# A change to a kernel

A Trainium2 kernel in raw Bass. Each change is traced through the code before it is run; then its result is given, and at the end why.

## The inputs

The reference program's inputs, by name, type and shape:

~~~text
L0_attn_x: float32 [4, 1024, 128]
L0_attn_Wqkv_w: float32 [384, 128]
L0_attn_Wqkv_b: float32 [384]
L0_attn_gn_w: float32 [128]
L0_attn_gn_b: float32 [128]
L0_attn_out_w: float32 [128, 128]
L0_attn_out_b: float32 [128]
L0_ffn_router_w: float32 [16, 128]
L0_ffn_bias: float32 [16]
L0_ffn_gate_w: float32 [16, 128, 128]
L0_ffn_up_w: float32 [16, 128, 128]
L0_ffn_down_w: float32 [16, 128, 128]
L0_ffn_sh_gate_w: float32 [128, 256]
L0_ffn_sh_up_w: float32 [128, 256]
L0_ffn_sh_down_w: float32 [256, 128]
~~~

## The kernel

This version passes the check below. Parts that the changes do not touch are left out, as marked.

~~~python
from contextlib import ExitStack
import concourse.bass as bass
from concourse import mybir
F32 = mybir.dt.float32
F32R = mybir.dt.float32r
U32 = mybir.dt.uint32
ALU = mybir.AluOpType
ACT = mybir.ActivationFunctionType
AX = mybir.AxisListType
P = 128
HEAD = 4
EPS = 1e-5
GROUPS, PER_GROUP = 4, 4
TOP_GROUPS, TOP_K = 2, 4
ROUTED_SCALE = 2.5
SHARED = 2
BLOCK = 512
TILES = BLOCK // P
NEAR_ZERO = 2.0 ** -24
def macaron_kernel(nc, x, Wqkv_w, Wqkv_b, gn_w, gn_b, out_w, out_b, router_w, bias,
                   gate_w, up_w, down_w, sh_gate_w, sh_up_w, sh_down_w, out):
    BATCH, SEQ, D = x.shape
    E = router_w.shape[0]
    UNITS = SHARED + E
    PAIR = 2 * UNITS
    BT = SEQ // P
    NBLK = BATCH * SEQ // BLOCK
    STEPS = 2 * NBLK
    PAIRS = STEPS // 2
    LAST = PAIRS - 1
    ATT0, ATT1 = 2, BATCH + 2
    LAG = 4
    TS = 2
    SLOTS = 4
    ESEM = 4
    CSEM = 2
    AHEAD = 10
    ROUTE_OPS = 27
    CONSTS = 12
    IDENT_AT = 4
    ATT_OPS = 20
# ... lines 42 to 45 left out
    with ctx:
        def sb(name, shape, dt=F32):
            return ctx.enter_context(nc.sbuf_tensor(name, shape, dt))
        def pb(name):
            return ctx.enter_context(nc.psum_tensor(name, [P, 512], F32))
        def sem(name):
            return ctx.enter_context(nc.semaphore(name))
        X = sb("X", [P, BATCH * BT, P])
        W_in = sb("W_in", [P, UNITS, 3, P])
        W_hi = sb("W_hi", [P, UNITS, 3, P], F32R)
        W_lo = sb("W_lo", [P, UNITS, 3, P], F32R)
        XT = sb("XT", [P, BLOCK])
        XT_hi = sb("XT_hi", [P, 2, BLOCK], F32R)
        XT_lo = sb("XT_lo", [P, 2, BLOCK], F32R)
        S = sb("S", [P, 2, BLOCK])
        T = sb("T", [P, TS, BLOCK])
        A = sb("A", [P, SLOTS, BLOCK])
        A_hi = sb("A_hi", [P, SLOTS, BLOCK], F32R)
        A_lo = sb("A_lo", [P, SLOTS, BLOCK], F32R)
        CB = sb("CB", [P, E, BLOCK])
        YT = sb("YT", [P, BLOCK])
        bst = sb("bst", [P, TILES, 6])
        parts = sb("parts", [P, 5, TILES])
        nmean = sb("nmean", [P, TILES])
        vareps = sb("vareps", [P, TILES])
        rstd = sb("rstd", [P, TILES])
        shift = sb("shift", [P, TILES])
        XN = sb("XN", [P, TILES, P])
        lg = sb("lg", [P, TILES, E])
        near = sb("near", [P, TILES, E])
        sil = sb("sil", [P, TILES, E])
        rcl = sb("rcl", [P, TILES, E])
        score = sb("score", [P, TILES, E])
        sel = sb("sel", [P, TILES, E])
        hi2 = sb("hi2", [P, TILES * GROUPS, 2])
        lo2 = sb("lo2", [P, TILES * GROUPS, 2])
        top1 = sb("top1", [P, TILES * GROUPS])
# ... lines 83 to 99 left out
        CT = sb("CT", [E * TILES, P])
# ... lines 101 to 104 left out
        before = sb("before", [P, TILES, GROUPS, GROUPS])
# ... lines 106 to 109 left out
        RT = sb("RT", [P, E])
# ... lines 111 to 129 left out
        XA = sb("XA", [P, BT, P + 1])
        XAT = sb("XAT", [P, BT, P])
        GS = sb("GS", [P, P + 1])
# ... lines 133 to 140 left out
        AT = sb("AT", [P, P + 1])
# ... lines 142 to 160 left out
        yP = pb("yP")
        prepP = pb("prepP")
        backP = pb("backP")
        attP = pb("attP")
        combT = nc.dram_tensor("combT", [STEPS, E, BLOCK], F32, kind="Internal").ap()
        x_first, x_rest = sem("x_first"), sem("x_rest")
        w_in = [sem(f"w_in{i}") for i in range(1 + E // ESEM)]
        router_in, small_in = sem("router_in"), sem("small_in")
        const_seq = sem("const_seq")
        w_hi_done, w_lo_done, w_lo_late = sem("w_hi_done"), sem("w_lo_done"), sem("w_lo_late")
        setup_psum, setup_sb = sem("setup_psum"), sem("setup_sb")
        gate_done, up_done, down_done = sem("gate_done"), sem("up_done"), sem("down_done")
        silu_done, mul_done = sem("silu_done"), sem("mul_done")
        gate_weighted = sem("gate_weighted")
        high_done, low_done = sem("high_done"), sem("low_done")
        y_copied, y_back, x_updated = sem("y_copied"), sem("y_back"), sem("x_updated")
        stats_seq, rstd_ready, xn_ready = sem("stats_seq"), sem("rstd_ready"), sem("xn_ready")
        xt_done, xt_hi_ready, xt_lo_ready = sem("xt_done"), sem("xt_hi_ready"), sem("xt_lo_ready")
        xt_ready = sem("xt_ready")
        logits_done, silu_route, route_seq = sem("logits_done"), sem("silu_route"), sem("route_seq")
        norm_seq = sem("norm_seq")
        z_ready, row_added = sem("z_ready"), sem("row_added")
        ct_done, ct_ready, ct_stored = sem("ct_done"), sem("ct_ready"), sem("ct_stored")
        cb_in = [sem(f"cb_in{i}") for i in range(E // CSEM)]
        stored = sem("stored")
        att_seq = sem("att_seq")
        att_pow = sem("att_pow")
        att_pe = sem("att_pe")
        att_act = sem("att_act")
        xa_ready = sem("xa_ready")
        attended = sem("attended")
        block = ctx.enter_context(nc.Block())
        def gate_left(step, w):
            if w < SHARED:
                return silu_done, UNITS * step + w + 1
            return gate_weighted, E * step + w - SHARED + 1
        @block.sync
        def _(sp):
# ... lines 199 to 227 left out
            def spread_weights(t, first):
                sp.wait_ge(ct_ready, t + 1)
                sp.dma_start(combT[bass.ds(t, 1)].rearrange("o e (j p) -> (o e j) p", p=P),
                             CT[:, :]).then_inc(ct_stored, 16)
                sp.wait_ge(ct_stored, 16 * (t + 1))
                for g in range(E // CSEM):
                    if not first:
                        sp.wait_ge(gate_weighted, E * (t - 1) + (g + 1) * CSEM)
                    src = combT[bass.ds(t, 1), g * CSEM:(g + 1) * CSEM, :]
                    sp.dma_start(CB[:, g * CSEM:(g + 1) * CSEM, :],
                                 src.broadcast_to([P, CSEM, BLOCK])).then_inc(cb_in[g], 16)
            def store(t):
                sp.wait_ge(x_updated, t + 1)
                blk = t - NBLK
                dst = out_v[bass.ds(blk // 2, 1), bass.ds(blk % 2, 1)]
                sp.dma_start(dst.rearrange("b h p j d -> (b h p) j d"),
                             X[:, bass.ds(blk * TILES, TILES), :]).then_inc(stored, 16)
# ... lines 245 to 252 left out
        @block.gpsimd
        def _(pool):
            def split_low(unit):
                pool.wait_ge(w_hi_done, unit + 1)
                pool.tensor_tensor(W_lo[:, unit, :, :], W_in[:, unit, :, :],
                                   W_hi[:, unit, :, :].bitcast(F32),
                                   ALU.subtract).then_inc(w_lo_done, 1)
            def split_activations(n, slot):
                pool.wait_ge(high_done, n + 1)
                pool.tensor_tensor(A_lo[:, slot, :], A[:, slot, :], A_hi[:, slot, :].bitcast(F32),
                                   ALU.subtract).then_inc(low_done, 1)
            def step_rstd(t):
                pool.wait_ge(stats_seq, 4 * (t + 1))
                pool.tensor_tensor(rstd[:, :], vareps[:, :], half[:, 0:TILES],
                                   ALU.pow).then_inc(rstd_ready, 1)
                pool.wait_ge(rstd_ready, 2 * t + 1)
                pool.tensor_tensor(shift[:, :], nmean[:, :], rstd[:, :], ALU.mult).then_inc(rstd_ready, 1)
            def next_low(t, q):
                pool.wait_ge(xt_hi_ready, t + 1)
                pool.tensor_tensor(XT_lo[:, q, :], XT[:, :], XT_hi[:, q, :].bitcast(F32),
                                   ALU.subtract).then_inc(xt_lo_ready, 1)
            pool.memset(ident[:, :], 0.0).then_inc(const_seq, 1)
            pool.memset(half[:, :], -0.5).then_inc(const_seq, 1)
            pool.memset(ones[:, :], 1.0).then_inc(const_seq, 1)
            pool.wait_ge(const_seq, 3)
            pool.affine_select(out=ident[:, :], in_=ident[:, :], compare_op=ALU.not_equal, fill=1.0,
                               base=0, pattern=[[-1, P]], channel_multiplier=1).then_inc(const_seq, 1)
            step_rstd(0)
            pool.memset(before[:, :, :, :], 1.0).then_inc(const_seq, 1)
            pool.memset(XA[:, :, :], 1.0).then_inc(const_seq, 1)
            pool.memset(blk1[:, :], 1.0).then_inc(const_seq, 1)
# ... lines 284 to 295 left out
            pool.affine_select(out=heads, in_=heads, compare_op=ALU.is_ge, fill=0.0, base=HEAD - 1,
                               pattern=[[HEAD, P // HEAD], [0, HEAD]],
                               channel_multiplier=-1).then_inc(const_seq, 1)
            def pair(p, first, attention, last):
                n = PAIR * p
                for u in range(PAIR):
                    w, s = u % UNITS, u // UNITS
                    early = first and s == 0
                    if early and w == 1:
                        step_rstd(1)
                    if w == 13 and not last:
                        step_rstd(2 * p + s + 2)
                    if w == (7 if early else 1) and not (last and s == 1):
                        next_low(2 * p + s + 1, (s + 1) % 2)
                    if attention and u == 3:
                        pool.wait_ge(att_seq, ATT_OPS * (p - ATT0) + 4)
                        pool.tensor_tensor(arstd[:, :], avar[:, :], half[:, :],
                                           ALU.pow).then_inc(att_pow, 1)
                        pool.wait_ge(att_pow, 3 * (p - ATT0) + 1)
                        pool.tensor_tensor(ashift[:, :], anmean[:, :], arstd[:, :],
                                           ALU.mult).then_inc(att_pow, 1)
                    if attention and u == 27:
                        pool.wait_ge(att_seq, ATT_OPS * (p - ATT0) + 15)
                        pool.tensor_tensor(grstd[:, :], gvar[:, :], half[:, 0:1],
                                           ALU.pow).then_inc(att_pow, 1)
                    if not (first and u == 0):
                        split_activations(n + u - 1, (u - 1) % SLOTS)
            for unit in range(AHEAD):
# ... lines 324 to 334 left out
        def _(pe):
            def product(dst, hi_w, lo_w, hi_x, lo_x, start, stop):
                pe.matmul(dst, hi_w, hi_x, start=start, stop=False)
                pe.matmul(dst, lo_w, hi_x, start=False, stop=False)
                return pe.matmul(dst, hi_w, lo_x, start=False, stop=stop)
            def down(n, u, t):
                w = u % UNITS
                if w == 0 and not (isinstance(t, int) and t == 0):
                    pe.wait_ge(y_copied, t)
                pe.wait_ge(low_done, n + u + 1)
                product(yP[:, :], W_hi[:, w, 2, :], W_lo[:, w, 2, :], A_hi[:, u % SLOTS, :],
                        A_lo[:, u % SLOTS, :], w == 0, w == UNITS - 1).then_inc(down_done, 1)
            def transpose_back(t):
                pe.wait_ge(y_copied, t + 1)
                for j in range(TILES):
                    mm = pe.transpose(backP[:, j * P:(j + 1) * P], YT[:, j * P:(j + 1) * P], ident[:, :])
                mm.then_inc(y_back, 1)
            def transpose_next(t):
                pe.wait_ge(xn_ready, 2 * (t + 1))
                if not (isinstance(t, int) and t == 0):
                    pe.wait_ge(ct_ready, t)
                for j in range(TILES):
                    mm = pe.transpose(prepP[:, j * P:(j + 1) * P], XN[:, j, :], ident[:, :])
                mm.then_inc(xt_done, 1)
            def logits(t):
                pe.wait_ge(xt_ready, t + 1)
                for j in range(TILES):
                    mm = pe.matmul(prepP[:, j * E:(j + 1) * E], XT[:, j * P:(j + 1) * P], RT[:, :],
                                   start=True, stop=True)
                mm.then_inc(logits_done, 1)
            def transpose_weights(t):
                pe.wait_ge(route_seq, ROUTE_OPS * (t + 1))
                pe.transpose(prepP[:, 0:P], comb[:, :], ident[:, :]).then_inc(ct_done, 1)
            def attention_stage(u, b):
                v = ATT_OPS * b
                if u == 9:
                    pe.wait_ge(xa_ready, b + 1)
                    for j in range(BT):
                        mm = pe.matmul(attP[:, 0:P + 1], XA[:, j, 0:P], XA[:, j, :],
                                       start=(j == 0), stop=(j == BT - 1))
                    mm.then_inc(att_pe, 1)
                if u in (9, 12):
                    g = (u - 9) // 3
                    if g == 0:
                        pe.wait_ge(x_updated, 2 * (b + ATT0))
                    else:
                        pe.wait_ge(att_act, 6 * b + 2)
                    for j in range(TILES):
                        mm = pe.transpose(backP[:, j * P:(j + 1) * P], XA[:, g * TILES + j, 0:P], ident[:, :])
                    mm.then_inc(att_pe, 1)
                if u == 13:
                    pe.wait_ge(att_act, 6 * b + 1)
                    pe.wait_ge(att_seq, v + 5)
                    pe.matmul(attP[:, 0:P], GS[:, 0:P], WvT[:, :], start=True, stop=True)
                    pe.matmul(attP[:, P:2 * P], s_row[:, :], WvT[:, :], start=True, stop=True)
                    pe.matmul(attP[:, 2 * P:3 * P], s_row[:, :], ident[:, :],
                              start=True, stop=True).then_inc(att_pe, 1)
                if u == 16:
                    pe.wait_ge(att_seq, v + 8)
                    pe.matmul(attP[:, 0:P], WkT[:, :], P1[:, :], start=True, stop=True).then_inc(att_pe, 1)
                if u == 18:
                    pe.wait_ge(att_seq, v + 10)
                    pe.matmul(attP[:, 0:P + 1], Mm[:, :], Wq[:, :], start=True, stop=True)
                    pe.matmul(attP[:, 2 * P:3 * P], Wq[:, 0:P], Mm[:, :],
                              start=True, stop=True).then_inc(att_pe, 1)
                if u == 20:
                    pe.wait_ge(att_act, 6 * b + 5)
                    pe.matmul(attP[:, 0:P + 1], Am[:, :], Gc[:, :], start=True, stop=True).then_inc(att_pe, 1)
                if u == 23:
                    pe.wait_ge(att_seq, v + 12)
                    pe.matmul(attP[:, 2 * P:2 * P + 1], blkm[:, :], chmean[:, :],
                              start=True, stop=True).then_inc(att_pe, 1)
                if u == 26:
                    pe.wait_ge(att_seq, v + 14)
                    pe.matmul(attP[:, 3 * P:3 * P + 1], blkm[:, :], dev2[:, :],
                              start=True, stop=True).then_inc(att_pe, 1)
                if u == 31:
                    pe.wait_ge(att_seq, v + 19)
                    pe.matmul(attP[:, 0:P], ATs[:, :], WoT[:, :], start=True, stop=True)
                    pe.matmul(attP[:, P:2 * P], zb[:, :], WoT[:, :], start=True, stop=True).then_inc(att_pe, 1)
                if u == 34:
                    pe.wait_ge(att_act, 6 * b + 6)
                    pe.wait_ge(att_seq, v + 20)
                    pe.wait_ge(x_updated, 2 * (b + ATT0) + 1)
                    for g, bank in enumerate((attP, backP)):
                        for j in range(TILES):
                            mm = pe.matmul(bank[:, j * P:(j + 1) * P], XAT[:, g * TILES + j, :], Bm[:, :],
                                           start=True, stop=True)
                        mm.then_inc(att_pe, 1)
            def pair(p, first, attention, last, after=False):
                n, t0 = PAIR * p, 2 * p
                for u in range(PAIR + (LAG if last else 0)):
                    w, s = u % UNITS, u // UNITS
                    if u < PAIR:
                        if first and u < UNITS:
                            if u < AHEAD:
                                pe.wait_ge(w_lo_done, u + 1)
                            else:
                                pe.wait_ge(w_lo_late, u + 1 - AHEAD)
                        if w == 0:
                            pe.wait_ge(xt_lo_ready, t0 + s + 1)
                        left = gate_left(t0 + (u - 2) // UNITS, (u - 2) % UNITS)
                        for i, (dst, done, left) in enumerate(((gateP[u % 2], gate_done, left),
                                                               (upP[u % 2], up_done, (mul_done, n + u - 1)))):
                            if not (first and u < 2):
                                pe.wait_ge(*left)
                            product(dst[:, :], W_hi[:, w, i, :], W_lo[:, w, i, :], XT_hi[:, s, :],
                                    XT_lo[:, s, :], True, True).then_inc(done, 1)
                    if not (first and u < LAG):
                        down(n, u - LAG, t0 + (u - LAG) // UNITS)
                    if w == 6 and not (first and s == 0):
                        if attention and s == 1:
                            pe.wait_ge(att_act, 6 * (p - ATT0) + 3)
                        if s == 0 and after:
                            pe.wait_ge(attended, 2 * (p - ATT0 + 1))
                        transpose_back(t0 + s - 1)
                    if first and u == 1:
                        transpose_weights(0)
                    if first and u == 6:
                        pe.wait_ge(small_in, 16 * 10)
                        for i, matrix in enumerate((Wk_in, Wv_in, Wo_in)):
                            mm = pe.transpose(attP[:, i * P:(i + 1) * P], matrix[:, :], ident[:, :])
                        mm.then_inc(setup_psum, 1)
                    early = first and s == 0
                    if early and w == 5:
                        transpose_next(1)
                    if not (last and s >= 1):
                        if w == (7 if early else 1):
                            logits(t0 + s + 1)
                        if w == (16 if early else 11):
                            transpose_weights(t0 + s + 1)
                    if w == 17 and not last:
                        transpose_next(t0 + s + 2)
                    if attention:
                        attention_stage(u, p - ATT0)
            pe.wait_ge(const_seq, IDENT_AT)
            pe.wait_ge(router_in, 32)
            pe.transpose(attP[:, 3 * P:3 * P + E], R_in[:, :], ident[0:E, 0:E]).then_inc(setup_psum, 1)
            transpose_next(0)
            pe.wait_ge(setup_sb, 1)
            logits(0)
            pair(0, True, False, False)
# ... lines 477 to 484 left out
        @block.scalar
        def _(act):
            def split_high(unit):
                if unit == 0:
                    act.wait_ge(w_in[0], 48)
                if unit >= SHARED and (unit - SHARED) % ESEM == 0:
                    act.wait_ge(w_in[1 + (unit - SHARED) // ESEM], 48)
                act.copy(W_hi[:, unit, :, :], W_in[:, unit, :, :]).then_inc(w_hi_done, 1)
            def copy_y(t):
                act.wait_ge(down_done, UNITS * (t + 1))
                act.copy(YT[:, :], yP[:, :]).then_inc(y_copied, 1)
            def normalise(t, blk, part):
                act.wait_ge(rstd_ready, 2 * (t + 1))
                for j in range(part * TILES // 2, (part + 1) * TILES // 2):
                    ins = act.activation(XN[:, j, :], X[:, bass.ds(blk * TILES + j, 1), :]
                                         .rearrange("p o d -> p (o d)"), ACT.Identity,
                                         scale=rstd[:, j:j + 1], bias=shift[:, j:j + 1])
                ins.then_inc(xn_ready, 1)
            def next_high(t, q):
                act.wait_ge(xt_ready, t + 1)
                act.copy(XT_hi[:, q, :], XT[:, :]).then_inc(xt_hi_ready, 1)
            def route_silu(t):
                act.wait_ge(route_seq, ROUTE_OPS * t + 3)
                act.activation(sil[:, :, :], lg[:, :, :], ACT.Silu).then_inc(silu_route, 1)
            def copy_weights(t):
                act.wait_ge(ct_done, t + 1)
                if not (isinstance(t, int) and t == 0):
                    act.wait_ge(ct_stored, 16 * t)
                act.copy(CT[:, :], prepP[0:E * TILES, 0:P]).then_inc(ct_ready, 1)
            def attention_stage(u, b):
                if 4 <= u < 8:
                    if u == 4:
                        act.wait_ge(att_pow, 3 * b + 2)
                    for j in range(2 * (u - 4), 2 * (u - 3)):
                        ins = act.activation(XA[:, j, 0:P], X[:, bass.ds(b * BT + j, 1), :]
                                             .rearrange("p o d -> p (o d)"), ACT.Identity,
                                             scale=arstd[:, j:j + 1], bias=ashift[:, j:j + 1])
                    if u == 7:
                        ins.then_inc(xa_ready, 1)
                if u == 10:
                    act.wait_ge(att_pe, 12 * b + 1)
                    act.copy(GS[:, :], attP[:, 0:P + 1]).then_inc(att_act, 1)
                if u in (10, 13):
                    g = (u - 10) // 3
                    act.wait_ge(att_pe, 12 * b + 2 + g)
                    act.copy(XAT[:, g * TILES:(g + 1) * TILES, :], backP[:, :]).then_inc(att_act, 1)
                if u == 19:
                    act.wait_ge(att_pe, 12 * b + 6)
                    act.copy(AT[:, :], attP[:, 0:P + 1]).then_inc(att_act, 1)
                    act.copy(Am[:, :], attP[:, 2 * P:3 * P]).then_inc(att_act, 1)
                if u == 32:
                    act.wait_ge(att_pe, 12 * b + 10)
                    act.copy(Bm[:, :], attP[:, 0:P]).then_inc(att_act, 1)
            def pair(p, first, attention, last):
                n, t0 = PAIR * p, 2 * p
                for u in range(PAIR + (LAG + 1 if last else 0)):
                    w, s = u % UNITS, u // UNITS
                    if w == LAG and not (first and s == 0):
                        copy_y(t0 + s - 1)
                    if u < PAIR:
                        act.wait_ge(gate_done, n + u + 1)
                        if w < SHARED:
                            if not (first and u < 2):
                                act.wait_ge(mul_done, n + u - 1)
                            dst = S[:, u % 2, :]
                        else:
                            dst = gateP[u % 2][:, :]
                        act.activation(dst, gateP[u % 2][:, :], ACT.Silu).then_inc(silu_done, 1)
                    if first and u == 1:
                        copy_weights(0)
                    if first and u == 7:
                        act.wait_ge(setup_psum, 2)
                        for i, matrix in enumerate((WkT, WvT, WoT)):
                            act.copy(matrix[:, :], attP[:, i * P:(i + 1) * P]).then_inc(setup_sb, 1)
                    if first and u + AHEAD < UNITS:
                        split_high(u + AHEAD)
                    if u <= PAIR and not (first and u == 0):
                        v = u - 1
                        act.wait_ge(mul_done, n + v + 1)
                        if not (first and v < SLOTS):
                            act.wait_ge(down_done, n + v + 1 - SLOTS)
                        act.copy(A_hi[:, v % SLOTS, :], A[:, v % SLOTS, :]).then_inc(high_done, 1)
                    early = first and s == 0
                    if early and w in (2, 3):
                        normalise(1, 1, w - 2)
                    if not (last and s >= 1):
                        if w == (6 if early else 0):
                            next_high(t0 + s + 1, (s + 1) % 2)
                        if w == (9 if early else 3):
                            route_silu(t0 + s + 1)
                        if w == (17 if early else 12):
                            copy_weights(t0 + s + 1)
                    if w in (14, 16) and not last:
                        normalise(t0 + s + 2, 2 * ((p + 1) % BATCH) + s, w // 2 - 7)
                    if attention:
                        attention_stage(u, p - ATT0)
            act.wait_ge(const_seq, 2)
            act.activation(warm[:, :], half[:, 0:1], ACT.Silu)
            act.wait_ge(setup_psum, 1)
            act.copy(RT[:, :], attP[:, 3 * P:3 * P + E]).then_inc(setup_sb, 1)
            normalise(0, 0, 0)
            normalise(0, 0, 1)
            next_high(0, 0)
# ... lines 588 to 601 left out
        def _(dve):
            def merge_stats(seq, base, halves, nmean_out, var_out, tmp):
                dve.wait_ge(seq, base + 1)
                dve.tensor_tensor(tmp[:, 0, :], halves[:, :, 1], halves[:, :, 4], ALU.add)
                dve.tensor_tensor(tmp[:, 1, :], halves[:, :, 1], halves[:, :, 4], ALU.subtract)
                dve.tensor_tensor(tmp[:, 2, :], halves[:, :, 2], halves[:, :, 5], ALU.add).then_inc(seq, 1)
                dve.wait_ge(seq, base + 2)
                dve.tensor_scalar(nmean_out, tmp[:, 0, :], -0.5, None, ALU.mult)
                dve.scalar_tensor_tensor(tmp[:, 3, :], tmp[:, 1, :], 0.25, tmp[:, 1, :], ALU.mult, ALU.mult)
                dve.tensor_scalar(tmp[:, 4, :], tmp[:, 2, :], 1.0 / P, EPS, ALU.mult,
                                  ALU.add).then_inc(seq, 1)
                dve.wait_ge(seq, base + 3)
                dve.tensor_tensor(var_out, tmp[:, 3, :], tmp[:, 4, :], ALU.add).then_inc(seq, 1)
            def split_low(unit):
                dve.wait_ge(w_hi_done, unit + 1)
                dve.tensor_tensor(W_lo[:, unit, :, :], W_in[:, unit, :, :],
                                  W_hi[:, unit, :, :].bitcast(F32), ALU.subtract).then_inc(w_lo_late, 1)
            def stats(t, blk):
                for j in range(TILES):
                    ins = dve.bn_stats(bst[:, j, :], X[:, bass.ds(blk * TILES + j, 1), :]
                                       .rearrange("p o d -> p (o d)"))
                ins.then_inc(stats_seq, 1)
                merge_stats(stats_seq, 4 * t, bst, nmean[:, :], vareps[:, :], parts)
            def next_full(t):
                dve.wait_ge(xt_done, t + 1)
                if not (isinstance(t, int) and t == 0):
                    dve.wait_ge(xt_lo_ready, t)
                dve.tensor_copy(XT[:, :], prepP[:, :]).then_inc(xt_ready, 1)
            G16 = TILES * GROUPS
            comb_v = comb[:, 0:E * TILES].rearrange("p (e j) -> p j e", j=TILES)
            def route(t, part):
                base = ROUTE_OPS * t
                sel4 = sel[:, :, :].rearrange("p t (g i) -> p (t g) i", i=PER_GROUP)
                if part == 0:
                    dve.wait_ge(logits_done, t + 1)
                    flat = prepP[:, 0:TILES * E]
                    near_f = near[:, :, :].rearrange("p t e -> p (t e)")
                    dve.tensor_scalar(near_f, flat, -NEAR_ZERO, None, ALU.is_gt).then_inc(route_seq, 1)
                    dve.wait_ge(route_seq, base + 1)
                    dve.scalar_tensor_tensor(near_f, flat, NEAR_ZERO, near_f, ALU.is_lt,
                                             ALU.mult).then_inc(route_seq, 1)
                    dve.wait_ge(route_seq, base + 2)
                    dve.scalar_tensor_tensor(lg[:, :, :].rearrange("p t e -> p (t e)"), near_f, NEAR_ZERO,
                                             flat, ALU.mult, ALU.add).then_inc(route_seq, 1)
                    dve.wait_ge(route_seq, base + 3)
                    dve.reciprocal(rcl[:, :, :], lg[:, :, :]).then_inc(route_seq, 1)
                if part == 1:
# ... lines 649 to 653 left out
                    dve.tensor_tensor(sel[:, :, :], score[:, :, :], ebias[:, :, :],
                                      ALU.add).then_inc(route_seq, 1)
                    dve.wait_ge(route_seq, base + 6)
                    dve.tensor_tensor(hi2[:, :, :], sel4[:, :, 0:2], sel4[:, :, 2:4],
# ... lines 658 to 660 left out
                if part == 2:
# ... lines 662 to 668 left out
                    dve.tensor_tensor(gsc[:, :, :].rearrange("p t g -> p (t g)"), top1[:, :], mid[:, :],
                                      ALU.add).then_inc(route_seq, 1)
                if part == 3:
                    dve.wait_ge(route_seq, base + 13)
# ... lines 673 to 680 left out
                    dve.tensor_tensor(gt[:, :, :, :], gt[:, :, :, :], eq[:, :, :, :],
                                      ALU.add).then_inc(route_seq, 1)
                    dve.wait_ge(route_seq, base + 17)
                    dve.tensor_reduce(grank[:, :], gt[:, :, :, :].rearrange("p t g h -> p (t g) h"),
                                      AX.X, ALU.add).then_inc(route_seq, 1)
                if part == 4:
                    dve.wait_ge(route_seq, base + 18)
# ... lines 688 to 694 left out
                    dve.wait_ge(route_seq, base + 20)
                    dve.scalar_tensor_tensor(mk, gm, -1.0, pk, ALU.add, ALU.add).then_inc(route_seq, 1)
                if part == 5:
                    for j in range(TILES):
                        ins = dve.max(top8[:, j, :], masked[:, j, :])
                    ins.then_inc(route_seq, 1)
                if part == 6:
                    for j in range(TILES):
                        ins = dve.max_index(idx8[:, j, :], top8[:, j, :], masked[:, j, :])
                    ins.then_inc(route_seq, 1)
                    dve.wait_ge(route_seq, base + 23)
                    places = idx8[:, :, 0:TOP_K].unsqueeze(2).broadcast_to([P, TILES, E, TOP_K])
                    dve.tensor_tensor(hot[:, :, :, :], enum[:, :, :, :], places,
                                      ALU.is_equal).then_inc(route_seq, 1)
                if part == 7:
                    dve.wait_ge(route_seq, base + 24)
                    dve.tensor_reduce(emask[:, :, :], hot[:, :, :, :], AX.X, ALU.add).then_inc(route_seq, 1)
                    dve.wait_ge(route_seq, base + 25)
                    dve.tensor_tensor(wsel[:, :, :], emask[:, :, :], score[:, :, :],
                                      ALU.mult).then_inc(route_seq, 1)
                    dve.wait_ge(route_seq, base + 26)
                    dve.tensor_reduce(wsum[:, :], wsel[:, :, :], AX.X, ALU.add).then_inc(norm_seq, 1)
                    dve.wait_ge(norm_seq, 3 * t + 1)
                    dve.tensor_scalar(wsum[:, :], wsum[:, :], 1e-20, None, ALU.add).then_inc(norm_seq, 1)
                    dve.wait_ge(norm_seq, 3 * t + 2)
                    dve.reciprocal(wrec[:, :], wsum[:, :]).then_inc(norm_seq, 1)
# ... lines 721 to 724 left out
            def residual(t, blk):
                dve.wait_ge(y_back, t + 1)
                xb = X[:, bass.ds(blk * TILES, TILES), :].rearrange("p j d -> p (j d)")
                dve.scalar_tensor_tensor(xb, backP[:, :], 0.5, xb, ALU.mult,
                                         ALU.add).then_inc(x_updated, 1)
            def attention_stage(u, b):
                v = ATT_OPS * b
                if u < 3:
# ... lines 733 to 737 left out
                    if u == 2:
                        ins.then_inc(att_seq, 1)
                        merge_stats(att_seq, v, ast, anmean[:, :], avar[:, :], aparts)
                if u == 11:
# ... lines 742 to 745 left out
                    dve.tensor_scalar(nmu[:, :], GS[:, P:P + 1], -1.0 / SEQ / SEQ, None, ALU.mult)
                    dve.tensor_scalar(Gn[:, :], GS[:, 0:P], 1.0 / SEQ, None, ALU.mult).then_inc(att_seq, 1)
                if u == 14:
                    dve.wait_ge(att_pe, 12 * b + 4)
# ... lines 750 to 752 left out
                    dve.scalar_tensor_tensor(rv[:, :], bvb[:, :], float(SEQ), attP[:, P:2 * P],
                                             ALU.mult, ALU.add).then_inc(att_seq, 1)
                    dve.scalar_tensor_tensor(Gc[:, 0:P], attP[:, 2 * P:3 * P], nmu[:, :], Gn[:, :],
                                             ALU.mult, ALU.add).then_inc(att_seq, 1)
                if u == 17:
                    dve.wait_ge(att_pe, 12 * b + 5)
                    dve.scalar_tensor_tensor(Mf[:, :], rv[:, :], bk[:, :], attP[:, 0:P],
                                             ALU.mult, ALU.add).then_inc(att_seq, 1)
                    dve.wait_ge(att_seq, v + 9)
                    dve.tensor_tensor(Mm[:, :], Mf[:, :], blk1[:, :], ALU.mult).then_inc(att_seq, 1)
                if u == 21:
# ... lines 764 to 766 left out
                    dve.tensor_tensor(chmean[:, :], attP[:, P:P + 1], AT[:, P:P + 1],
                                      ALU.add).then_inc(att_seq, 1)
                if u == 24:
                    dve.wait_ge(att_seq, v + 12)
# ... lines 771 to 776 left out
                    dve.scalar_tensor_tensor(dev2[:, :], dev[:, :], dev[:, :], chvar[:, :],
                                             ALU.mult, ALU.add).then_inc(att_seq, 1)
                if u == 27:
                    dve.wait_ge(att_pe, 12 * b + 9)
                    dve.tensor_scalar(gvar[:, :], attP[:, 3 * P:3 * P + 1], EPS, None,
                                      ALU.add).then_inc(att_seq, 1)
                if u == 29:
                    dve.wait_ge(att_pow, 3 * b + 3)
                    dve.tensor_tensor(gsc1[:, :], grstd[:, :], gw[:, :], ALU.mult).then_inc(att_seq, 1)
                    dve.wait_ge(att_seq, v + 16)
                    dve.tensor_tensor(gms[:, :], gmean[:, :], gsc1[:, :], ALU.mult)
                    dve.tensor_scalar(ATs[:, :], AT[:, 0:P], gsc1[:, :], None, ALU.mult).then_inc(att_seq, 1)
                    dve.wait_ge(att_seq, v + 17)
                    dve.tensor_tensor(gsh[:, :], gb[:, :], gms[:, :], ALU.subtract).then_inc(att_seq, 1)
                    dve.wait_ge(att_seq, v + 18)
                    dve.scalar_tensor_tensor(z1[:, :], AT[:, P:P + 1], gsc1[:, :], gsh[:, :],
                                             ALU.mult, ALU.add).then_inc(z_ready, 1)
                    dve.wait_ge(z_ready, b + 1)
                    dve.tensor_scalar(zb[:, :], ones[:, :], z1[:, :], None, ALU.mult).then_inc(att_seq, 1)
                if u == 33:
                    dve.wait_ge(att_pe, 12 * b + 10)
                    dve.wait_ge(att_act, 6 * b + 6)
                    dve.tensor_tensor(brow[:, :], attP[:, P:2 * P], bob[:, :], ALU.add).then_inc(att_seq, 1)
                if u == 34:
                    dve.wait_ge(att_seq, v + 20)
                    for g in range(BT // TILES):
                        xb = X[:, bass.ds(b * BT + g * TILES, TILES), :]
                        dve.tensor_tensor(xb, xb, brow[:, :].unsqueeze(1).broadcast_to([P, TILES, P]),
                                          ALU.add).then_inc(row_added, 1)
                if u == 35:
                    for g, bank in enumerate((attP, backP)):
                        xb = X[:, bass.ds(b * BT + g * TILES, TILES), :].rearrange("p j d -> p (j d)")
                        dve.wait_ge(att_pe, 12 * b + 11 + g)
                        dve.wait_ge(row_added, 2 * b + 1 + g)
                        dve.tensor_tensor(xb, bank[:, :], xb, ALU.add).then_inc(attended, 1)
            def weight(t, u, w):
                e = w - SHARED
                if e % CSEM == 0:
                    dve.wait_ge(cb_in[e // CSEM], 16 * (t + 1))
                dve.tensor_tensor(T[:, u % TS, :], gateP[u % 2][:, :], CB[:, e, :],
                                  ALU.mult).then_inc(gate_weighted, 1)
            def pair(p, first, attention, last):
                n, t0 = PAIR * p, 2 * p
                for u in range(PAIR):
                    w, s = u % UNITS, u // UNITS
                    early = first and s == 0
                    if w in ((13, 14) if early else (7, 8)) and not (last and s == 1):
                        dve.wait_ge(route_seq, ROUTE_OPS * (t0 + s + 1) + (21 if w in (7, 13) else 22))
                    dve.wait_ge(silu_done, n + u + 1)
                    if w < SHARED:
                        gated = S[:, u % 2, :]
                    else:
                        weight(t0 + s, u, w)
                        gated = T[:, u % TS, :]
                        dve.wait_ge(gate_weighted, E * (t0 + s) + w - SHARED + 1)
                    dve.wait_ge(up_done, n + u + 1)
                    if not (first and u < SLOTS):
                        dve.wait_ge(low_done, n + u + 1 - SLOTS)
                    dve.tensor_tensor(A[:, u % SLOTS, :], upP[u % 2][:, :], gated,
                                      ALU.mult).then_inc(mul_done, 1)
                    if w == 7 and not (first and s == 0):
                        residual(t0 + s - 1, 2 * ((p - 1 + s) % BATCH) + (1 - s))
                    if early and w == 0:
                        dve.wait_ge(x_rest, 16 * BATCH)
                        stats(1, 1)
                    if not (last and s == 1):
                        at = 6 if early else 0
                        if w == at:
                            next_full(t0 + s + 1)
                        if at + 2 <= w < at + 10:
                            route(t0 + s + 1, w - at - 2)
                    if w == 12 and not last:
                        dve.wait_ge(mul_done, n + u + 1)
                        stats(t0 + s + 2, 2 * ((p + 1) % BATCH) + s)
                    if first and u + AHEAD < UNITS:
                        split_low(u + AHEAD)
                    if attention:
                        attention_stage(u, p - ATT0)
            dve.memset(comb[:, :], 0.0)
            dve.wait_ge(x_first, 16)
            stats(0, 0)
            next_full(0)
            dve.wait_ge(router_in, 32)
            dve.wait_ge(const_seq, CONSTS)
            dve.wait_ge(xt_hi_ready, 1)
            dve.tensor_tensor(XT_lo[:, 0, :], XT[:, :], XT_hi[:, 0, :].bitcast(F32),
                              ALU.subtract).then_inc(xt_lo_ready, 1)
            dve.tensor_scalar(blkm[:, :], blk1[:, :], 1.0 / HEAD, None, ALU.mult).then_inc(attended, 2)
            for part in range(8):
                if part in (5, 6):
                    dve.wait_ge(route_seq, 21 if part == 5 else 22)
                route(0, part)
            pair(0, True, False, False)
            for p in range(1, ATT0):
                pair(p, False, False, False)
            with dve.Fori(ATT0, ATT1) as p:
                pair(p, False, True, False)
# ... lines 874 to 877 left out
_INS = ["L0_attn_x", "L0_attn_Wqkv_w", "L0_attn_Wqkv_b", "L0_attn_gn_w", "L0_attn_gn_b",
        "L0_attn_out_w", "L0_attn_out_b", "L0_ffn_router_w", "L0_ffn_bias", "L0_ffn_gate_w",
        "L0_ffn_up_w", "L0_ffn_down_w", "L0_ffn_sh_gate_w", "L0_ffn_sh_up_w", "L0_ffn_sh_down_w"]
_OUTS = [((4, 1024, 128), "float32")]
def kernel(**inputs):
# ... lines 883 to 888 left out
    for name in _INS:
        a = _np.ascontiguousarray(inputs[name])
        arrays[f"in_{name}_dram"] = a
        args.append(nc.dram_tensor(f"in_{name}_dram", a.shape, _mybir.dt.from_np(a.dtype), kind="ExternalInput").ap())
    for i, (shape, dtype) in enumerate(_OUTS):
        dt = _mybir.dt.from_np(_np.dtype(dtype))
        args.append(nc.dram_tensor(f"out_{i}_dram", shape, dt, kind="ExternalOutput").ap())
# ... lines 896 to 900 left out
~~~

## The check

Each version is built for the chip and then run in the instruction-level simulator with its race detector on. The run must end, and the outputs must be finite and agree with the reference within bounds. A version can fail by a data race, a semaphore race, a deadlock, NaN or inf, wrong values, a read of memory that it has not written, or a refusal by the build. The simulator fills memory that was never written with NaN and refuses most reads of bytes that still belong to an earlier tile. The race detector takes semaphore waits and drains, with what follows from them, as order. Queue order serves between TensorE's matmuls and transposes, except in the row-tile case below; on another engine it does not order a compute instruction's write after an earlier compute instruction's read, whatever the distance. It also counts as data races, when nothing orders them, two engines on one PSUM bank and 32-partition quadrant, reads included; two matmuls from different row tiles of one tiling mode into one bank and quadrant; and two Pool instructions in which different Q7 cores both read or both write the same 16 partitions, the cores being counted from each operand's start partition. A wait on an engine's compute instruction covers its earlier compute instructions. Most reads of SBUF or PSUM bytes last written under another tensor's name are refused, padding included.

## Change 1, to the kernel above

~~~diff
--- before.py
+++ after.py
@@ -65,8 +65,7 @@
         CB = sb("CB", [P, E, BLOCK])
         YT = sb("YT", [P, BLOCK])
         bst = sb("bst", [P, TILES, 6])
-        parts = sb("parts", [P, 5, TILES])
-        nmean = sb("nmean", [P, TILES])
+        mv = sb("mv", [P, TILES, 2])
         vareps = sb("vareps", [P, TILES])
         rstd = sb("rstd", [P, TILES])
         shift = sb("shift", [P, TILES])
@@ -175,7 +174,7 @@
         high_done, low_done = sem("high_done"), sem("low_done")
         y_copied, y_back, x_updated = sem("y_copied"), sem("y_back"), sem("x_updated")
         stats_seq, rstd_ready, xn_ready = sem("stats_seq"), sem("rstd_ready"), sem("xn_ready")
-        xt_done, xt_hi_ready, xt_lo_ready = sem("xt_done"), sem("xt_hi_ready"), sem("xt_lo_ready")
+        xt_done, xt_lo_ready = sem("xt_done"), sem("xt_lo_ready")
         xt_ready = sem("xt_ready")
         logits_done, silu_route, route_seq = sem("logits_done"), sem("silu_route"), sem("route_seq")
         norm_seq = sem("norm_seq")
@@ -262,13 +261,16 @@
                 pool.tensor_tensor(A_lo[:, slot, :], A[:, slot, :], A_hi[:, slot, :].bitcast(F32),
                                    ALU.subtract).then_inc(low_done, 1)
             def step_rstd(t):
-                pool.wait_ge(stats_seq, 4 * (t + 1))
+                pool.wait_ge(stats_seq, 2 * (t + 1))
+                pool.tensor_scalar(vareps[:, :], mv[:, :, 1], EPS, None, ALU.add).then_inc(rstd_ready, 1)
+                pool.wait_ge(rstd_ready, 3 * t + 1)
                 pool.tensor_tensor(rstd[:, :], vareps[:, :], half[:, 0:TILES],
                                    ALU.pow).then_inc(rstd_ready, 1)
-                pool.wait_ge(rstd_ready, 2 * t + 1)
-                pool.tensor_tensor(shift[:, :], nmean[:, :], rstd[:, :], ALU.mult).then_inc(rstd_ready, 1)
+                pool.wait_ge(rstd_ready, 3 * t + 2)
+                pool.scalar_tensor_tensor(shift[:, :], mv[:, :, 0], -1.0, rstd[:, :],
+                                          ALU.mult, ALU.mult).then_inc(rstd_ready, 1)
             def next_low(t, q):
-                pool.wait_ge(xt_hi_ready, t + 1)
+                pool.wait_ge(xt_ready, t + 1)
                 pool.tensor_tensor(XT_lo[:, q, :], XT[:, :], XT_hi[:, q, :].bitcast(F32),
                                    ALU.subtract).then_inc(xt_lo_ready, 1)
             pool.memset(ident[:, :], 0.0).then_inc(const_seq, 1)
@@ -305,7 +307,7 @@
                         step_rstd(1)
                     if w == 13 and not last:
                         step_rstd(2 * p + s + 2)
-                    if w == (7 if early else 1) and not (last and s == 1):
+                    if w == (7 if early else 2) and not (last and s == 1):
                         next_low(2 * p + s + 1, (s + 1) % 2)
                     if attention and u == 3:
                         pool.wait_ge(att_seq, ATT_OPS * (p - ATT0) + 4)
@@ -459,9 +461,9 @@
                     if early and w == 5:
                         transpose_next(1)
                     if not (last and s >= 1):
-                        if w == (7 if early else 1):
+                        if w == (7 if early else 2):
                             logits(t0 + s + 1)
-                        if w == (16 if early else 11):
+                        if w == (16 if early else 12):
                             transpose_weights(t0 + s + 1)
                     if w == 17 and not last:
                         transpose_next(t0 + s + 2)
@@ -494,15 +496,18 @@
                 act.wait_ge(down_done, UNITS * (t + 1))
                 act.copy(YT[:, :], yP[:, :]).then_inc(y_copied, 1)
             def normalise(t, blk, part):
-                act.wait_ge(rstd_ready, 2 * (t + 1))
+                act.wait_ge(rstd_ready, 3 * (t + 1))
                 for j in range(part * TILES // 2, (part + 1) * TILES // 2):
                     ins = act.activation(XN[:, j, :], X[:, bass.ds(blk * TILES + j, 1), :]
                                          .rearrange("p o d -> p (o d)"), ACT.Identity,
                                          scale=rstd[:, j:j + 1], bias=shift[:, j:j + 1])
                 ins.then_inc(xn_ready, 1)
             def next_high(t, q):
-                act.wait_ge(xt_ready, t + 1)
-                act.copy(XT_hi[:, q, :], XT[:, :]).then_inc(xt_hi_ready, 1)
+                act.wait_ge(xt_done, t + 1)
+                act.copy(XT_hi[:, q, :], prepP[:, :])
+                if not (isinstance(t, int) and t == 0):
+                    act.wait_ge(xt_lo_ready, t)
+                act.copy(XT[:, :], prepP[:, :]).then_inc(xt_ready, 1)
             def route_silu(t):
                 act.wait_ge(route_seq, ROUTE_OPS * t + 3)
                 act.activation(sil[:, :, :], lg[:, :, :], ACT.Silu).then_inc(silu_route, 1)
@@ -570,9 +575,9 @@
                     if not (last and s >= 1):
                         if w == (6 if early else 0):
                             next_high(t0 + s + 1, (s + 1) % 2)
-                        if w == (9 if early else 3):
+                        if w == (9 if early else 4):
                             route_silu(t0 + s + 1)
-                        if w == (17 if early else 12):
+                        if w == (17 if early else 13):
                             copy_weights(t0 + s + 1)
                     if w in (14, 16) and not last:
                         normalise(t0 + s + 2, 2 * ((p + 1) % BATCH) + s, w // 2 - 7)
@@ -621,12 +626,10 @@
                     ins = dve.bn_stats(bst[:, j, :], X[:, bass.ds(blk * TILES + j, 1), :]
                                        .rearrange("p o d -> p (o d)"))
                 ins.then_inc(stats_seq, 1)
-                merge_stats(stats_seq, 4 * t, bst, nmean[:, :], vareps[:, :], parts)
-            def next_full(t):
-                dve.wait_ge(xt_done, t + 1)
-                if not (isinstance(t, int) and t == 0):
-                    dve.wait_ge(xt_lo_ready, t)
-                dve.tensor_copy(XT[:, :], prepP[:, :]).then_inc(xt_ready, 1)
+            def whole_stats():
+                for j in range(TILES):
+                    ins = dve.bn_aggr(mv[:, j, :], bst[:, j, :])
+                ins.then_inc(stats_seq, 1)
             G16 = TILES * GROUPS
             comb_v = comb[:, 0:E * TILES].rearrange("p (e j) -> p j e", j=TILES)
             def route(t, part):
@@ -820,8 +823,10 @@
                 for u in range(PAIR):
                     w, s = u % UNITS, u // UNITS
                     early = first and s == 0
-                    if w in ((13, 14) if early else (7, 8)) and not (last and s == 1):
-                        dve.wait_ge(route_seq, ROUTE_OPS * (t0 + s + 1) + (21 if w in (7, 13) else 22))
+                    if w == 12 and not last:
+                        dve.wait_ge(stats_seq, 2 * (t0 + s + 2) + 1)
+                    if w in ((13, 14) if early else (8, 9)) and not (last and s == 1):
+                        dve.wait_ge(route_seq, ROUTE_OPS * (t0 + s + 1) + (21 if w in (8, 13) else 22))
                     dve.wait_ge(silu_done, n + u + 1)
                     if w < SHARED:
                         gated = S[:, u % 2, :]
@@ -839,13 +844,15 @@
                     if early and w == 0:
                         dve.wait_ge(x_rest, 16 * BATCH)
                         stats(1, 1)
+                        dve.wait_ge(stats_seq, 3)
+                        whole_stats()
                     if not (last and s == 1):
-                        at = 6 if early else 0
-                        if w == at:
-                            next_full(t0 + s + 1)
-                        if at + 2 <= w < at + 10:
-                            route(t0 + s + 1, w - at - 2)
+                        at = 8 if early else 3
+                        if at <= w < at + 8:
+                            route(t0 + s + 1, w - at)
                     if w == 12 and not last:
+                        whole_stats()
+                    if w == 11 and not last:
                         dve.wait_ge(mul_done, n + u + 1)
                         stats(t0 + s + 2, 2 * ((p + 1) % BATCH) + s)
                     if first and u + AHEAD < UNITS:
@@ -855,10 +862,11 @@
             dve.memset(comb[:, :], 0.0)
             dve.wait_ge(x_first, 16)
             stats(0, 0)
-            next_full(0)
+            dve.wait_ge(stats_seq, 1)
+            whole_stats()
             dve.wait_ge(router_in, 32)
             dve.wait_ge(const_seq, CONSTS)
-            dve.wait_ge(xt_hi_ready, 1)
+            dve.wait_ge(xt_ready, 1)
             dve.tensor_tensor(XT_lo[:, 0, :], XT[:, :], XT_hi[:, 0, :].bitcast(F32),
                               ALU.subtract).then_inc(xt_lo_ready, 1)
             dve.tensor_scalar(blkm[:, :], blk1[:, :], 1.0 / HEAD, None, ALU.mult).then_inc(attended, 2)
~~~

### Trace

1. The hunks, in order.
- Buffers: `parts` and `nmean` go; `mv` [P, TILES, 2] comes.
- Semaphores: `xt_hi_ready` goes.
- `step_rstd`: waits `stats_seq` 2(t+1); Pool now writes `vareps`; `rstd_ready` counts 3 per step; `shift` comes from `mv`.
- `next_low`: waits `xt_ready`; non-early slot w 1 to 2.
- PE: `logits` w 1 to 2, `transpose_weights` w 11 to 12.
- ACT: `normalise` waits 3(t+1). `next_high` reads bank prepP twice and writes `XT_hi` and `XT`. `route_silu` moves 3 to 4, `copy_weights` 12 to 13.
- DVE: `next_full` goes, `whole_stats` (bn_aggr) comes.
- DVE pair: early waits at w 12; route waits at (8,9); route parts at w 3..10 (early 8..15); `stats` at w 11, `whole_stats` at w 12.
- DVE prologue: waits `stats_seq` 1 and `xt_ready` 1.

2. Counts of `stats_seq`. Prologue: `stats(0,0)` gives 1, `wait_ge(stats_seq, 1)`, aggregate gives 2. Step 0, w 0: `stats(1,1)` gives 3, wait 3, aggregate gives 4. Step 0, w 11: `stats(2)` gives 5; at w 12 the wait is 2*(0+0+2)+1 = 5, then 6. Step 7: `stats(9)` gives 19, wait 2*9+1 = 19, then 20. The last pair skips all of it through `not last`. Pool's wait 2(t+1) is 2, 4, 6 and 20 for t = 0, 1, 2 and 9. All agree.

3. Does bn_aggr read stale `bst`? The waited increment sits on the last of four bn_stats and covers the earlier three. Is the next bn_stats write ordered after bn_aggr's read, which DVE queue order alone does not give? At w 11, `dve.wait_ge(mul_done, n + u + 1)` waits for this unit's own multiply, issued after the previous step's aggregate. For `stats(1,1)`, the waits on `route_seq` in `route(0, ...)` are later DVE instructions than aggregate 0. Both pairs are ordered.

4. Is `mv` overwritten while Pool reads it? Aggregate T is issued in step T-2, w 12. Pool's reads for T-1 end with its `shift` instruction, `rstd_ready` 3T. ACT `normalise(T-1)` waits for exactly 3T, then comes xn_ready, PE `transpose_next(T-1)`, xt_done, ACT `next_high`, xt_ready, PE `logits(T-1)`, and DVE `route(T-1, 0)` waits `logits_done` T at w 3 of step T-2 (early w 8). That precedes w 12. For T = 1, DVE has waited `xt_ready` 1, which follows `normalise(0)` waiting 3. Closed.

5. Pool's three operations. `vareps` is written, waited as 3t+1, read into `rstd`, waited as 3t+2, then `shift`. The next `vareps` write follows the wait 3t+2 that covered its read. The next `rstd` write follows a wait 3(t+1)+1, a later Pool instruction than the previous `shift`. ACT's reads of old `rstd` and `shift` finished before Pool's `stats_seq` wait could pass: DVE `stats(t)` is issued after the `logits_done` wait of step 4. All operands are SBUF, fp32, partition 0, so no two cores share partitions and no PSUM is touched. Whether Pool takes `scalar_tensor_tensor` is something the Trainium skill does not say; nothing printed excludes it.

6. Values. The old merge used elements 1 and 4 as half means and (2+5)/P as the within-half variance, so `bst` is the usual bn_stats record, and bn_aggr should give mean and population variance of 128 values. `mv[:, :, 1] + EPS` matches the old `vareps`; `mean * -1.0 * rstd` matches `nmean * rstd`. Each `mv` element is written before its first read. That closes on arithmetic; bn_aggr's output order rests on its usual meaning.

7. `next_high(t, q)` writes `XT_hi[:, q]` after only `xt_done` t+1. Are the readers of step t-2 finished? PE issues `transpose_next(t)` at w 17 of step t-2, after that unit's gate and up products, and matmuls complete in order as the Trainium skill's TensorE page states, so xt_done covers them. Pool's `next_low(t-2)` read is covered because PE waited `xt_lo_ready` t-1 before those products. Step 0 uses q = 1 for t = 1, untouched before.

8. The write of `XT`. Readers are `next_low(t-1)` and `logits(t-1)`. The first is covered by `act.wait_ge(xt_lo_ready, t)`; for t = 1 that is DVE's subtraction. `logits(t-1)` is earlier on PE than `transpose_next(t)`, so xt_done covers it. `xt_ready` sits on the second copy and covers the `XT_hi` copy, so Pool's and DVE's waits on it see both. PE sees `XT_hi` through `xt_lo_ready`, which follows. `XT_lo[:, q]` is overwritten after xt_ready, hence after xt_done and the old products.

9. Bank prepP. The cycle is transpose, ACT's two reads, `logits` after `xt_ready`, DVE route part 0 after `logits_done`, `transpose_weights` after `route_seq` 27(t+1), ACT `copy_weights` after `ct_done`, `transpose_next` after `ct_ready`. Can DVE's reads of flat meet ACT's? They end before `transpose_weights`, which ACT's next read follows. No bank conflict. ACT may read PSUM, and its outputs are SBUF. Writing `XN` for the next step needed PE's transposes done: ACT itself now waits xt_done in `next_high`.

10. Does DVE still get order that `next_full` supplied? Its xt_done and xt_lo_ready waits protected only `XT` and prepP, both now ACT's. `XT_lo` of slot 0 in the prologue waits `xt_ready` 1. PE's old knowledge of DVE through xt_ready matters for prepP, which step 9 orders by route_seq.

11. Route shift. Non-early part k runs at w = 3+k: part 5 at 8, part 6 at 9; the pre-waits 21 at w 8 and 22 at w 9 fit. Early part k runs at 8+k: 13 and 14, fit by `w in (8, 13)`. Part 7 ends at w 10 (early 15); PE transposes at 12 (16); ACT copies at 13 (17). Part 1's unseen lines (left out) presumably take `silu_route`; ACT supplies it at w 4 (early 9), the same unit as part 1.

12. Is there a waiting cycle? Step 0: DVE w 0, Pool u 1, ACT w 2 and 3, PE w 5 `transpose_next(1)`, ACT w 6, PE and Pool w 7, DVE w 8. PE at u 7 needs only DVE u 5. Middle step: PE w 17, ACT w 0, PE and Pool w 2, DVE w 3, ACT w 4, DVE w 4 to 10, PE w 12, ACT w 13, PE w 17. DVE w 12, Pool w 13 and ACT w 14/16 feed `xn_ready` before PE w 17. Attention: ACT u 18 needs PE u 17, ACT u 19 needs PE u 18; PE u 12 needs DVE u 10, before DVE u 11 waits for ACT u 10. PE u 20 issues `logits` before DVE u 21 needs it. No edge turns back. The last pair omits s = 1 consistently on PE, ACT, Pool and DVE.

13. `stats` one unit earlier: X block for step T. At p 3, block 0 was last written in pair 2 at u 35 by DVE; the mul_done wait covers that write. At p 5, s 1, block 5 was attended in pair 4. The residual of w 7 precedes too. Closed.

14. Weighing. No fault was found. The riskiest new access is ACT's write of `XT_hi[:, q]` straight after `act.wait_ge(xt_done, t + 1)`; it is closed by `transpose_next` standing at w 17 behind the last products. The remaining doubt is builder acceptance of the Pool operation and any use of removed names in left-out lines. The forecast is a pass.

Verdict before the run: it passes the check (chance of passing: 87 in 100).

### Result

The version was refused by the build.

~~~text
ValueError: I-300: Engine Pool is invalid for TensorScalarPtr instruction. Must be DVE. A scalar_tensor_tensor runs only on the Vector engine (DVE), and the compiler refuses the program. Use nc.vector.scalar_tensor_tensor
  line 904, in kernel: macaron_kernel(nc, *args)
  line 252, in macaron_kernel: @block.gpsimd
  line 282, in _: step_rstd(0)
  line 270, in step_rstd: pool.scalar_tensor_tensor(shift[:, :], mv[:, :, 0], -1.0, rstd[:, :],
~~~

## Trying a fix

The build refuses an instruction by its engine: a `scalar_tensor_tensor` becomes TensorScalarPtr, which must run on DVE. Line 282 calls `step_rstd(0)`, and line 270 issues `pool.scalar_tensor_tensor(shift[:, :], mv[:, :, 0], -1.0, rstd[:, :], ...)`. The change put it there because `nmean`, the mean already negated, was removed, so sign and product were folded into one Pool instruction. Step 5 voiced the doubt but let it pass. It is the only such Pool call in the printed lines. A repair that stays on Pool must form -mean * rstd from instructions that Pool takes. Moving the product to DVE would make DVE wait for Pool's power. Negating on Pool into a restored `nmean` beside the `vareps` instruction keeps the division of work and all three `rstd_ready` increments.

~~~diff
--- before.py
+++ after.py
@@ -67,4 +67,5 @@
         bst = sb("bst", [P, TILES, 6])
         mv = sb("mv", [P, TILES, 2])
+        nmean = sb("nmean", [P, TILES])
         vareps = sb("vareps", [P, TILES])
         rstd = sb("rstd", [P, TILES])
@@ -263,4 +264,5 @@
             def step_rstd(t):
                 pool.wait_ge(stats_seq, 2 * (t + 1))
+                pool.tensor_scalar(nmean[:, :], mv[:, :, 0], -1.0, None, ALU.mult)
                 pool.tensor_scalar(vareps[:, :], mv[:, :, 1], EPS, None, ALU.add).then_inc(rstd_ready, 1)
                 pool.wait_ge(rstd_ready, 3 * t + 1)
@@ -268,6 +270,5 @@
                                    ALU.pow).then_inc(rstd_ready, 1)
                 pool.wait_ge(rstd_ready, 3 * t + 2)
-                pool.scalar_tensor_tensor(shift[:, :], mv[:, :, 0], -1.0, rstd[:, :],
-                                          ALU.mult, ALU.mult).then_inc(rstd_ready, 1)
+                pool.tensor_tensor(shift[:, :], nmean[:, :], rstd[:, :], ALU.mult).then_inc(rstd_ready, 1)
             def next_low(t, q):
                 pool.wait_ge(xt_ready, t + 1)
~~~

The product returns to `tensor_tensor`, which Pool already runs. The wait for 3t+1 also covers the earlier `nmean` write. The next `nmean` write follows Pool's `stats_seq` wait, and the aggregate behind it follows `normalise`, which waited for the previous `shift`. Counts stay 3 per step, and `nmean` needs 16 bytes per partition. The remaining risks are a later refusal of Pool's `tensor_scalar`, the bn_aggr output, and a race that the refusal hid. Chance of passing: 86 in 100.

The patched version passed the check.

The run confirms that the build takes `tensor_scalar` on Pool, that the one increment after both Pool instructions suffices for `nmean`, and that the refusal hid no second fault that this check finds; the patched version was not run on a chip. The patch cures the fault for the check. It adds no wait and gives up only the removal of `nmean`, plus one Pool instruction per step.

## Why change 1 failed

The rule that decides the case comes from the builder's message: `scalar_tensor_tensor` is accepted on DVE alone, and the refusal falls while the Pool stream is being built, so no semaphore or schedule matters. Before the change `merge_stats` negated the mean on DVE, and Pool's `shift` line was a plain `tensor_tensor`, which needed no fused form.

On a chip. The build refuses this version, so no program exists and nothing reaches a chip.

The trace in hindsight. Step 5 went wrong. It raised whether Pool takes `scalar_tensor_tensor` and answered "nothing printed excludes it"; step 14 then left builder acceptance as a remaining doubt under a forecast of a pass. An untried pairing of engine and operation was given little weight because no text was found to forbid it.

The printed code held a warning, though not a proof. Every other printed `scalar_tensor_tensor` is called on `dve`, in `merge_stats`, `route`, `residual` and `attention_stage`. The printed Pool stream before the change computes only with `tensor_tensor`, `memset` and `affine_select`. The change therefore brought two operation forms new to the printed Pool code, and step 5 questioned only one by name. The runs separate them: `tensor_scalar` on Pool stands in the patched version, which passed, so novelty on an engine was a risk and not a verdict.

The semaphore counts in steps 2 to 5 and the slots in step 11 recount correctly. The patched version keeps those counts and the reordered `XT_hi` and `XT` copies, which supports steps 7 to 9 in the simulator.

To carry over. When a change moves arithmetic to Pool, check each operation form against what the builder takes on that engine; `scalar_tensor_tensor` is accepted on DVE only. A form that the printed code issues on one engine alone is a risk to be weighed when it appears on another.
